# A change to a kernel

A Trainium2 kernel in raw Bass for eight cores. Each change is traced through the code before it is run; then its result is given, and at the end why.

## The inputs

From the reference program:

~~~python
kernel_name = 'mk_macaron_d1_jaxref_1024_391525'
def setup_inputs(seed: int = 0):
    np.random.seed(seed)
    _w = jnp.asarray
    def _L0_attn_setup():
        import jax, jax.numpy as jnp
        import numpy as np
        H = 16
        WIN = 256
        key = jax.random.key(seed)
        k1, k2, k3, k4 = jax.random.split(key, 4)
        B, N, C = (2, 4096, 1024)
        x = jax.random.normal(k1, (B, N, C), dtype=jnp.float32)
        w_qkv = jax.random.normal(k2, (C, 3 * C), dtype=jnp.float32) * 0.02
        w_proj = jax.random.normal(k3, (C, C), dtype=jnp.float32) * 0.02
        b_proj = jax.random.normal(k4, (C,), dtype=jnp.float32) * 0.02
        return {'x': x, 'w_qkv': w_qkv, 'w_proj': w_proj, 'b_proj': b_proj}
    _L0_attn_in = _L0_attn_setup()
    def _L0_ffn_setup():
        import jax, jax.numpy as jnp
        import numpy as np
        B, S, H, E = (4, 2048, 1024, 8)
        key = jax.random.key(seed)
        k1, k2, k3 = jax.random.split(key, 3)
        scale_w = 1.0 / np.sqrt(H)
        return {'x': jax.random.normal(k1, (B, S, H), dtype=jnp.float32), 'router_w': jax.random.normal(k2, (H, E), dtype=jnp.float32) * scale_w, 'router_b': jnp.zeros((E,), dtype=jnp.float32), 'expert_w': jax.random.normal(k3, (E, H, H), dtype=jnp.float32) * scale_w, 'expert_b': jnp.zeros((E, H), dtype=jnp.float32)}
    _L0_ffn_in = _L0_ffn_setup()
    _d = {
        "L0_attn_x": _L0_attn_in["x"],
        "L0_attn_w_qkv": _L0_attn_in["w_qkv"],
        "L0_attn_w_proj": _L0_attn_in["w_proj"],
        "L0_attn_b_proj": _L0_attn_in["b_proj"],
        "L0_ffn_router_w": _L0_ffn_in["router_w"],
        "L0_ffn_router_b": _L0_ffn_in["router_b"],
        "L0_ffn_expert_w": _L0_ffn_in["expert_w"],
        "L0_ffn_expert_b": _L0_ffn_in["expert_b"],
    }
    _x0 = _d["L0_attn_x"]
    _d["L0_attn_x"] = jax.random.normal(jax.random.fold_in(jax.random.key(seed), 1), (32, 2048, 1024), dtype=_x0.dtype)
    del _x0
    return _d
~~~

## The kernel

This version passes the check below. Parts that the changes do not touch are left out, as marked.

~~~python
import numpy as np
import concourse.bass as bass
import concourse.mybir as mybir
from concourse.bass_utils import run_bass_kernel_spmd
F32 = mybir.dt.float32
BF16 = mybir.dt.bfloat16
U32 = mybir.dt.uint32
I32 = mybir.dt.int32
AF = mybir.ActivationFunctionType
ALU = mybir.AluOpType
AX = mybir.AxisListType
B_TOT, S, DM = 32, 2048, 1024
H, DH = 16, 64
NCORE = 8
NSEQ = B_TOT // NCORE
NB = S // 128
NBLK = NSEQ * NB
KC = DM // 128
NE = 8
EPS = 1e-5
NT = NSEQ * S
BAT = 4
NBAT = NBLK // BAT
NPAGE = NBLK + NE - 1
FAR = 1.0e9
LAG = 3
U0, U1 = -20, 4 * NBLK + 15
def chunks_of(b):
    return [c for c in range(3) if 0 <= b % NB + c - 1 < NB]
# ... lines 30 to 38 left out
        for half, at in ((0, LAG + 4), (1, LAG + 5)):
# ... lines 40 to 42 left out
UNITS = fill_units()
UNIT_AT = {(kind, which): i for i, (_, kind, which) in enumerate(UNITS)}
BY_ACT = [0]
BY_DVE = [0]
# ... lines 47 to 49 left out
def units_of(u):
    return [i for i, x in enumerate(UNITS) if x[0] == u]
STEP_UNITS = {u: units_of(u) for u in range(U0, U1)}
class Queue:
    def __init__(self, eng):
        self.e = eng
        self.seen = {}
    def wait_ge(self, sem, n):
        if n > self.seen.get(sem.name, 0):
            self.e.wait_ge(sem, n)
            self.seen[sem.name] = n
    def landed(self, sems, i):
        if i >= 0:
            self.wait_ge(sems[i % len(sems)], 16 * (i // len(sems) + 1))
    def landed_upto(self, sems, n):
        for j in range(len(sems)):
            done = len(range(j, n, len(sems)))
            self.wait_ge(sems[j], 16 * done)
class K:
    pass
def const_layout():
    at, out = 0, {}
    for name, n in (("desc", BAT * NE), ("tri", 72), ("p128", 1), ("evec", NE), ("eps", 1),
                    ("ln2", 1), ("zero", 1)):
        out[name] = (at, at + n)
        at += n
    return out, at
CONST, NCONST = const_layout()
def build_nc():
    nc = bass.Bass("TRN2", target_bir_lowering=False)
    k = K()
    k.x_d = nc.dram_tensor("x", [NT, DM], F32, kind="ExternalInput").ap()
    k.y_d = nc.dram_tensor("y", [NT, DM], F32, kind="ExternalOutput").ap()
    k.wqkv_d = nc.dram_tensor("wqkv", [128, KC, 3 * DM], F32, kind="ExternalInput").ap()
    k.wproj_d = nc.dram_tensor("wproj", [128, KC, DM], F32, kind="ExternalInput").ap()
    k.bproj_d = nc.dram_tensor("bproj", [1, DM], F32, kind="ExternalInput").ap()
    k.rw_d = nc.dram_tensor("rw", [128, KC, NE], F32, kind="ExternalInput").ap()
    k.rb_d = nc.dram_tensor("rb", [1, NE], F32, kind="ExternalInput").ap()
    k.ew_d = nc.dram_tensor("ew", [16, 128, NE, 512], F32, kind="ExternalInput").ap()
    k.eb_d = nc.dram_tensor("eb", [2, NE * 512], F32, kind="ExternalInput").ap()
    k.cf_d = nc.dram_tensor("cf", [128, NCONST], F32, kind="ExternalInput").ap()
    k.cb_d = nc.dram_tensor("cb", [128, 640], BF16, kind="ExternalInput").ap()
    k.xs_d = nc.dram_tensor("xs", [NPAGE * 128, DM], BF16, kind="ExternalOutput").ap()
    k.ys_d = nc.dram_tensor("ys", [NPAGE * 128, DM], BF16, kind="ExternalOutput").ap()
    k.x2_d = nc.dram_tensor("x2", [NT, DM], BF16, kind="ExternalOutput").ap()
    k.tab_d = nc.dram_tensor("tab", [2, 128], U32, kind="ExternalOutput").ap()
    held = []
    def sb(name, shape, dtype):
        t = nc.sbuf_tensor(name, shape, dtype)
        held.append(t)
        return t.__enter__()
    def drop(n):
        while len(held) > n:
            held.pop().__exit__(None, None, None)
    def sem(name):
        s = nc.semaphore(name)
        held.append(s)
        return s.__enter__()
    def sems(name, n):
        return [sem(f"{name}{i}") for i in range(n)]
    k.cf = sb("cf_sb", [128, NCONST], F32)
# ... lines 111 to 114 left out
    k.slot = sb("slot", [128, 2, NBLK], U32)
    k.gate = sb("gate", [128, 2, NBLK], F32)
    k.tabcol = sb("tabcol", [128, 2], U32)
    k.tabrow = sb("tabrow", [1, 2, 128], U32)
# ... lines 119 to 126 left out
    k.b4 = sb("b4", [128, 4], F32)
# ... lines 128 to 146 left out
    k.nmin = sb("nmin", [128, 4, 4], F32)
    k.sums = sb("sums", [128, 4, 4], F32)
    k.rec = sb("rec", [128, 4, 4], F32)
    shared = len(held)
    k.wk = [sb(f"wk{i}", [128, NE * 512], BF16) for i in range(16)]
    k.eb = [sb(f"eb{i}_sb", [128, NE * 512], BF16) for i in range(2)]
    k.xsT = sb("xsT", [128, 3, KC, 128], BF16)
    k.yst = sb("yst", [128, 3, DM], BF16)
    k.xa = sb("xa", [128, 3, DM], F32)
    k.xna = sb("xna", [128, 8, DM], BF16)
    k.xnaT = sb("xnaT", [128, 2, KC, 128], BF16)
    drop(len(held) - 3)
    k.x2c = sb("x2c", [128, 3, DM], BF16)
    k.yg = sb("yg", [128, 3, DM], BF16)
    k.yo = sb("yo", [128, 3, DM], F32)
    drop(shared)
    k.wqk = sb("wqk", [128, KC, 2 * DM], BF16)
    k.wv = sb("wv", [128, KC, DM], BF16)
    k.wp = sb("wp", [128, KC, DM], BF16)
    k.kT = sb("kT", [128, KC, 6 * 128], BF16)
    k.qT = sb("qT", [128, KC, 6 * 128], BF16)
    k.v = sb("vtok", [128, 8, DM], BF16)
    k.xnT = sb("xnT", [128, 2, KC, 256], BF16)
    k.p = sb("p", [128, 4, 4 * 384], BF16)
    k.pT = sb("pT", [128, 4, 12, 128], BF16)
    k.aT = sb("aT", [128, 2, KC, 128], BF16)
    k.x1 = sb("x1", [128, 8, DM], BF16)
    k.ysg = sb("ysg", [128, 2, DM], BF16)
    k.xb = sb("xb", [128, 2, DM], F32)
    k.xn2 = sb("xn2", [128, 2, DM], BF16)
    k.xn3 = sb("xn3", [128, 8, DM], BF16)
    k.xn3T = sb("xn3T", [128, 2, KC, 128], BF16)
    drop(shared)
    ps = nc.psum_tensor("PS", [128, 4096], F32)
    held.append(ps)
    k.ps = ps.__enter__()
    k.s_c = sems("const", 5)
    k.s_eb = sems("expert_bias", 2)
    k.s_wk = sems("expert_w", 16)
# ... lines 186 to 190 left out
    k.s_ys = sems("ys_out", 3)
    k.s_tab = sems("tab", 4)
    k.s_g = sems("ysg_in", 2)
    k.s_xb = sems("xb_in", 2)
    k.s_x2T = sems("xn2_T", 2)
    k.s_x3T = sems("xn3_T", 2)
    k.s_pT = sems("p_T", 4)
    k.s_x2o = sems("x2_out", 4)
    k.s_x2i = sems("x2_in", 3)
    k.s_yg = sems("yg_in", 3)
    k.s_y = sems("y_out", 3)
    k.s_mv = sems("ln_stats", 3)
    k.s_inv = sems("ln_inv", 3)
    k.s_xn = sems("ln_done", 3)
    k.s_lg = sem("logits")
    k.s_ls = sem("logits_shifted")
    k.s_ex = sem("router_exp")
    k.s_oh = sem("one_hot")
    k.s_rk = sem("ranks")
    k.s_rt = sem("slots")
    k.s_te = sem("table")
    k.s_xl = sem("experts_done")
    k.s_bias = sem("bias_added")
    k.s_yc = sem("combined")
    k.s_x1 = sem("x1")
    k.s_xbp = sem("x1_bproj")
    k.s_u = sem("unit")
    k.s_ua = sem("unit_evicted_act")
    k.s_ud = sem("unit_evicted_dve")
    k.s_s = sem("score")
    k.s_m = sem("score_least")
    k.s_e = sem("score_exp")
    k.s_pn = sem("p_normed")
    k.s_pv = sem("pv")
# ... lines 225 to 232 left out
    return nc
def bank(k, i, off=0, width=512):
    return k.ps[:, 512 * i + off:512 * i + off + width]
def cf(k, name, p=128):
    a, b = CONST[name]
    return k.cf[0:p, a:b]
def logit_cols(m):
    return 512 * (m % 2 if m < NBAT else 7)
def rank_cols(m):
    return 512 * (2 + m % 2) if m < NBAT else 512 * 7 + 256
def pages_after(b):
    return min(NPAGE, BAT * (b // BAT + 1) + NE - 1)
def combine_plan():
    plan, done = [[] for _ in range(NPAGE)], 0
    for i in range(NPAGE):
        while done < NBLK and (pages_after(done) + 2 <= i or i == NPAGE - 1):
            plan[i].append(done)
            done += 1
            if i < NPAGE - 1:
                break
    return plan
COMBINE = combine_plan()
class ExpertOffsets:
    def __init__(self, eng):
        self.e = eng
        self.reg = eng.alloc_register("expert")
    def load(self, entry):
        self.e.reg_load(self.reg, entry)
        return self.e.snap(self.reg, min_val=0, max_val=(NE - 1) * 512)
    def give_back(self, v, aps):
        for ap in aps:
            self.e.free_register(bass.RegisterHandle(self.e.lower_ap(ap).regref, self.e.engine))
        self.e.free_register(self.e.lower_val(v * 2))
        self.e.free_register(v.val)
def tensor_program(q, k):
    t = q.e
    def logits(m, b, src):
        j = b % BAT
        if j == 0:
            q.wait_ge(k.s_rt, m - 1 if m < NBAT else m)
        at = logit_cols(m) + NE * j
        for kk in range(KC):
            i = t.matmul(k.ps[:, at:at + NE], src[:, kk, :], k.rw[:, kk, :], start=(kk == 0), stop=(kk == KC - 1))
        i.then_inc(k.s_lg, 1)
    def ranks(m):
        q.wait_ge(k.s_oh, m + 1)
        q.wait_ge(k.s_rt, m - 1)
        at = rank_cols(m)
        oh = k.oh[:, m % 2, :, :]
        tri, ones = k.cb[:, 0:128], k.cb[:, 128:256]
# ... lines 283 to 289 left out
    offsets = ExpertOffsets(t)
    def experts(c):
        q.landed(k.s_tab[2 * c + 1:2 * c + 2], 0)
        v = offsets.load(k.tabrow[0:1, c, 0:1])
        for i in range(NPAGE):
            q.landed(k.s_xsT, c * NPAGE + i)
            if i == 0:
                for j in range(16):
                    q.wait_ge(k.s_wk[j], 16 * (c + 1))
            n = c * NPAGE + i
            q.wait_ge(k.s_bias, 2 * (n - 3) + 2)
            aps = [k.wk[j][:, bass.ds(v, 512)] for j in range(16)]
            ahead = None
            for kk in range(KC):
# ... lines 304 to 306 left out
                if kk == 3 and i + 1 < NPAGE:
                    ahead = offsets.load(k.tabrow[0:1, c, i + 1:i + 2])
            m.then_inc(k.s_xl, 1)
            offsets.give_back(v, aps)
            v = ahead
    def scores(u, pair):
# ... lines 313 to 328 left out
        for at, n, j in runs:
# ... lines 330 to 336 left out
        for sub in range(2):
            at = 512 * (2 * pair + sub) + 128 * side[0]
            out = bass.AP(k.ps, at, [[4096, 128], [256, w // 128], [1, 128]])
            m = t.matmul(out, k.cb[:, 256:384], k.cb[:, a:a + w], start=False, stop=True, skip_group_check=True)
        m.then_inc(k.s_s, 1)
    def unit(i):
        _, kind, which = UNITS[i]
# ... lines 344 to 365 left out
        else:
# ... lines 367 to 369 left out
            for kk in range(KC):
                m = t.matmul(bank(k, out), k.aT[:, b % 2, kk, :], k.wp[:, kk, 512 * half:512 * half + 512],
                             start=(kk == 0), stop=(kk == KC - 1))
        m.then_inc(k.s_u, 1)
    def pv(u):
        b, qd = u // 4, u % 4
# ... lines 376 to 378 left out
        for pair in range(2):
            for j, c in enumerate(ch):
                for sub in range(2):
                    h = 4 * qd + 2 * pair + sub
                    at = 512 * 4 + 256 * (u % 2) + 128 * pair
                    m = t.matmul(k.ps[64 * sub:64 * sub + 64, at:at + 128], k.v[:, (b + c - 1) % 8, 64 * h:64 * h + 64],
                                 k.pT[:, u % 4, (2 * pair + sub) * len(ch) + j, :],
                                 start=(j == 0), stop=(j == len(ch) - 1))
        m.then_inc(k.s_pv, 1)
    for i in range(5):
        q.landed(k.s_c[i:i + 1], 0)
# ... lines 390 to 415 left out
def vector_program(q, k):
    v = q.e
    turn = [0]
    def stats(which, n, src):
        j = turn[0] = 1 - turn[0]
        v.bn_stats(k.mv6[:, j, 0:6], src[:, 0:512])
        v.bn_stats(k.mv6[:, j, 6:12], src[:, 512:1024])
        v.drain()
        q.wait_ge(k.s_inv[which] if which else k.s_xn[0], n - 1)
        v.bn_aggr(k.mva[:, which, n % 2, :], k.mv6[:, j, :]).then_inc(k.s_mv[which], 1)
    def norm(which, n, out, src):
        q.wait_ge(k.s_inv[which], n + 1)
        v.tensor_scalar(out, src, k.mva[:, which, n % 2, 0:1], k.inv[:, which, n % 2, :],
                        op0=ALU.subtract, op1=ALU.mult).then_inc(k.s_xn[which], 1)
    def route_reset():
        for x in (k.cnt, k.lim, k.cur, k.lc, k.nxt, k.te):
            v.memset(x[:, :], 0.0)
        v.drain()
    def bat(ap, n=BAT):
        p, f = ap.ap[0], ap.ap[-1]
        return bass.AP(ap.tensor, ap.offset, [list(p), [0, n], list(f)])
    def per(ap, n=NE):
        p, f = ap.ap[0], ap.ap[-1]
        return bass.AP(ap.tensor, ap.offset, [list(p), list(f), [0, n]])
    def route1(m):
        lg, oh = k.lg[:, m % 2, :, :], k.oh[:, m % 2, :, :]
        desc = cf(k, "desc")
        q.wait_ge(k.s_lg, BAT * (m + 1))
        q.wait_ge(k.s_ex, m - 1)
        at = logit_cols(m)
# ... lines 446 to 448 left out
        v.drain()
        v.tensor_tensor(lg, lg, per(k.b4[:, :]), op=ALU.subtract).then_inc(k.s_ls, 1)
        v.drain()
        v.scalar_tensor_tensor(k.key[:, :, :], lg, 0.0, desc, op0=ALU.is_ge, op1=ALU.mult)
        v.drain()
        v.tensor_reduce(k.b4[:, :], k.key[:, :, :], axis=AX.X, op=ALU.max)
        v.drain()
        v.tensor_tensor(oh, desc, per(k.b4[:, :]), op=ALU.is_equal).then_inc(k.s_oh, 1)
    def route2(m):
        c, j0 = m // NBAT, BAT * (m % NBAT)
        ex, oh = k.ex[:, m % 2, :, :], k.oh[:, m % 2, :, :]
        q.wait_ge(k.s_rk, m + 1)
        at = rank_cols(m)
# ... lines 462 to 471 left out
        v.tensor_tensor(k.pm[:, :, :], bat(k.ni[:, :], NE + 1), cf(k, "tri"), op=ALU.mult)
# ... lines 473 to 479 left out
        v.tensor_scalar(k.e8[:, 1, :], k.nb[:, 0:NE], cf(k, "p128"), None, op0=ALU.is_le)
# ... lines 481 to 483 left out
        v.scalar_tensor_tensor(k.e8[:, 1, :], k.e8[:, 0, :], cf(k, "p128"), k.e8[:, 1, :], op0=ALU.is_gt, op1=ALU.mult)
# ... lines 485 to 492 left out
        v.tensor_tensor(k.lc[:, :], k.lim[:, :], k.cur[:, :], op=ALU.add)
        v.drain()
        v.tensor_reduce(k.sf[:, :], k.s4[:, :, :], axis=AX.X, op=ALU.add)
        q.wait_ge(k.s_ex, m + 1)
        v.tensor_reduce(k.b4[:, :], ex, axis=AX.X, op=ALU.add)
        v.drain()
        v.tensor_copy(k.slot[:, c, j0:j0 + BAT], k.sf[:, :])
        v.reciprocal(k.gate[:, c, j0:j0 + BAT], k.b4[:, :]).then_inc(k.s_rt, 1)
    def table(c):
        v.tensor_tensor(k.te[:, :], k.te[:, :], cf(k, "evec"), op=ALU.mult)
        v.drain()
        v.tensor_reduce(k.tf[:, :], k.te[:, :], axis=AX.X, op=ALU.add)
        v.drain()
        v.tensor_copy(k.tabcol[:, c:c + 1], k.tf[:, :]).then_inc(k.s_te, 1)
    offsets = ExpertOffsets(v)
    def bias(c, i):
        n = c * NPAGE + i
        at = offsets.load(k.tabrow[0:1, c, i:i + 1])
        aps = [k.eb[half][:, bass.ds(at, 512)] for half in range(2)]
        q.wait_ge(k.s_xl, n + 1)
        q.landed(k.s_ys, n - 3)
        for half in range(2):
            v.tensor_tensor(k.yst[:, n % 3, 512 * half:512 * half + 512], bank(k, 2 * (n % 3) + half), aps[half],
                            op=ALU.add).then_inc(k.s_bias, 1)
        offsets.give_back(at, aps)
    def combine(b):
        q.landed(k.s_x2i, b)
        q.landed(k.s_yg, b)
        q.landed(k.s_y, b - 3)
        v.scalar_tensor_tensor(k.yo[:, b % 3, :], k.yg[:, b % 3, :], k.gate[:, 1, b:b + 1], k.x2c[:, b % 3, :],
                               op0=ALU.mult, op1=ALU.add).then_inc(k.s_yc, 1)
    def row_min(u, pair):
        w = 128 * len(chunks_of(u // 4))
        q.wait_ge(k.s_s, 2 * u + pair + 1)
        v.tensor_reduce(k.nmin[:, u % 4, 2 * pair:2 * pair + 2],
                        bass.AP(k.ps, 1024 * pair, [[4096, 128], [512, 2], [1, w]]),
                        axis=AX.X, op=ALU.min).then_inc(k.s_m, 1)
    def recip(u):
        q.wait_ge(k.s_e, 4 * u + 4)
        v.reciprocal(k.rec[:, u % 4, :], k.sums[:, u % 4, :])
        v.drain()
        w = 128 * len(chunks_of(u // 4))
        for h in range(4):
            x = k.p[:, u % 4, w * h:w * (h + 1)]
            m = v.tensor_scalar(x, x, k.rec[:, u % 4, h:h + 1], None, op0=ALU.mult)
        m.then_inc(k.s_pn, 1)
    def first_residual(b):
        q.landed(k.s_g, b)
        q.landed(k.s_xb, b)
        q.landed(k.s_x2o, b - 8)
        v.scalar_tensor_tensor(k.x1[:, b % 8, :], k.ysg[:, b % 2, :], k.gate[:, 0, b:b + 1], k.xb[:, b % 2, :],
                               op0=ALU.mult, op1=ALU.add).then_inc(k.s_x1, 1)
        v.drain()
        stats(1, b, k.x1[:, b % 8, :])
    def second_residual(b, half):
        i = UNIT_AT[("proj", (b, half))]
        q.wait_ge(k.s_u, i + 1)
        q.wait_ge(k.s_xbp, b + 1)
        x = k.x1[:, b % 8, 512 * half:512 * half + 512]
        v.tensor_tensor(x, x, bank(k, 5 + i % 2), op=ALU.add).then_inc(k.s_ud, 1)
    for i in range(5):
        q.landed(k.s_c[i:i + 1], 0)
    route_reset()
    for b in range(NBLK + 3):
        if b < NBLK:
            q.landed(k.s_xa, b)
            stats(0, b, k.xa[:, b % 3, :])
        if b >= 5 and b % 4 == 1:
            route1(b // 4 - 1)
        if b >= 6 and b % 4 == 2:
            route2(b // 4 - 1)
    v.drain()
    table(0)
    q.landed(k.s_eb[0:1], 0)
    q.landed(k.s_eb[1:2], 0)
    q.landed(k.s_tab[1:2], 0)
    for i in range(NPAGE):
        bias(0, i)
    v.drain()
    route_reset()
    for u in range(U0, U1):
# ... lines 574 to 577 left out
        for half, at in ((0, LAG + 5), (1, LAG + 6)):
# ... lines 579 to 598 left out
        if (u - 27) % 16 == 0 and 0 <= (u - 27) // 16 < NBAT:
            route2(NBAT + (u - 27) // 16)
    v.drain()
    table(1)
    q.wait_ge(k.s_eb[0], 32)
    q.wait_ge(k.s_eb[1], 32)
    q.landed(k.s_tab[3:4], 0)
    for i in range(NPAGE):
        bias(1, i)
        for b in COMBINE[i]:
            combine(b)
def scalar_program(q, k):
    a = q.e
    def ln_inv(which, n):
        j = n % 2
        q.wait_ge(k.s_mv[which], n + 1)
        a.activation(k.lnv[:, which, j, :], k.mva[:, which, j, 1:2], AF.Ln, bias=cf(k, "eps"), scale=1.0)
        a.drain()
        q.wait_ge(k.s_xn[which], n - 1)
        a.activation(k.inv[:, which, j, :], k.lnv[:, which, j, :], AF.Exp, bias=cf(k, "zero"),
                     scale=-0.5).then_inc(k.s_inv[which], 1)
    def norm0(b):
        j = b % 2
        a.activation(k.nmi[:, j, 0:1], k.mva[:, 0, j, 0:1], AF.Copy, bias=0.0, scale=-1.0)
        a.drain()
        a.activation(k.nmi[:, j, 1:2], k.nmi[:, j, 0:1], AF.Copy, bias=0.0, scale=k.inv[:, 0, j, :])
        a.drain()
        q.landed(k.s_sc[0], b - 8)
        q.landed(k.s_xaT, b - 8)
        a.activation(k.xna[:, b % 8, :], k.xa[:, b % 3, :], AF.Identity, bias=k.nmi[:, j, 1:2],
                     scale=k.inv[:, 0, j, :]).then_inc(k.s_xn[0], 1)
    def router_exp(m):
        q.wait_ge(k.s_ls, m + 1)
        q.wait_ge(k.s_rt, m - 1)
        a.activation(k.ex[:, m % 2, :, :], k.lg[:, m % 2, :, :], AF.Exp, bias=cf(k, "ln2"), scale=1.0).then_inc(k.s_ex, 1)
    def store_ys(c, i):
        n = c * NPAGE + i
        q.wait_ge(k.s_bias, 2 * n + 2)
        a.dma_start(k.ys_d[128 * i:128 * i + 128, :], k.yst[:, n % 3, :]).then_inc(k.s_ys[n % 3], 16)
    def store_y(b):
        q.wait_ge(k.s_yc, b + 1)
        a.dma_start(k.y_d[128 * b:128 * b + 128, :], k.yo[:, b % 3, :]).then_inc(k.s_y[b % 3], 16)
    def exp(u, h):
        w = 128 * len(chunks_of(u // 4))
        q.wait_ge(k.s_m, 2 * u + h // 2 + 1)
        q.landed(k.s_pT, u - 4)
        a.activation(k.p[:, u % 4, w * h:w * (h + 1)], bank(k, h, 0, w), AF.Exp, bias=k.nmin[:, u % 4, h:h + 1],
                     scale=-1.0, accum_out=k.sums[:, u % 4, h:h + 1]).then_inc(k.s_e, 1)
    def evict(i):
        _, kind, which = UNITS[i]
        if kind == "proj":
            return
        q.wait_ge(k.s_u, i + 1)
        src = bank(k, 5 + i % 2)
        if kind == "v":
            b, half = which
            q.wait_ge(k.s_pv, 4 * (b - 6))
            a.copy(k.v[:, b % 8, 512 * half:512 * half + 512], src).then_inc(k.s_ua, 1)
            return
        g, j = which
        f = 2 * (j // 2)
        at = 256 * (g % 3)
        if j % 2 == 0:
            a.activation(k.qT[:, f:f + 2, at:at + 256], src, AF.Copy, bias=0.0, scale=-0.125).then_inc(k.s_ua, 1)
        else:
            a.copy(k.kT[:, f:f + 2, at:at + 256], src).then_inc(k.s_ua, 1)
    def evict_pv(u):
        b, half = u // 4, u % 4 // 2
        q.wait_ge(k.s_pv, u + 1)
        if b >= 2:
            q.wait_ge(k.s_u, UNIT_AT[("proj", (b - 2, 1))] + 1)
        a.copy(k.aT[:, b % 2, 4 * half:4 * half + 4, :], bank(k, 4)).then_inc(k.s_at, 1)
    for i in range(5):
        q.landed(k.s_c[i:i + 1], 0)
    for b in range(NBLK + 3):
        if b < NBLK:
            ln_inv(0, b)
            norm0(b)
        if b >= 5 and b % 4 == 1:
            router_exp(b // 4 - 1)
    for i in range(NPAGE):
        store_ys(0, i)
    for u in range(U0, U1):
        here = STEP_UNITS[u]
        if 0 <= u < 4 * NBLK:
# ... lines 684 to 694 left out
        for i in here[1:]:
            evict(i)
        if (u - LAG) % 2 == 1 and 0 <= u - LAG < 4 * NBLK:
            evict_pv(u - LAG)
        if (u - 25) % 16 == 0 and 0 <= (u - 25) // 16 < NBAT:
            router_exp(NBAT + (u - 25) // 16)
    for i in range(NPAGE):
        store_ys(1, i)
        for b in COMBINE[i]:
            store_y(b)
def gpsimd_program(q, k):
    p = q.e
    def expert_weights(c, j):
        p.dma_start(k.wk[j][:, :], k.ew_d[j]).then_inc(k.s_wk[j], 16)
    def expert_biases(c):
        for j in range(2):
            p.dma_start(k.eb[j][:, :], k.eb_d[j:j + 1, :].partition_broadcast(128)).then_inc(k.s_eb[j], 16)
    def scatter(c, b, src):
        p.indirect_dma_start(k.xs_d, bass.IndirectOffsetOnAxis(k.slot[:, c, b:b + 1], 0), src,
                             None).then_inc(k.s_sc[c][b % 8], 16)
    def gather(c, b, dst, sems):
        p.indirect_dma_start(dst, None, k.ys_d,
                             bass.IndirectOffsetOnAxis(k.slot[:, c, b:b + 1], 0)).then_inc(sems[b % len(sems)], 16)
    def add_bproj(b):
        q.wait_ge(k.s_xn[1], b + 1)
        x = k.x1[:, b % 8, :]
        p.tensor_tensor(x, x, k.bproj[:, :], op=ALU.add).then_inc(k.s_xbp, 1)
    p.dma_start(k.rw[:, :, :], k.rw_d).then_inc(k.s_c[2], 16)
    p.dma_start(k.bproj[:, :], k.bproj_d[0:1, :].partition_broadcast(128)).then_inc(k.s_c[3], 16)
    expert_weights(0, 0)
    for m in range(NBAT):
        if m + 1 < 16:
            expert_weights(0, m + 1)
        if m == 0:
            expert_biases(0)
        q.wait_ge(k.s_rt, m + 1)
        for b in range(BAT * m, BAT * (m + 1)):
            scatter(0, b, k.xna[:, b % 8, :])
    q.wait_ge(k.s_xl, NPAGE)
    p.dma_start(k.wqk[:, :, 0:DM], k.wqkv_d[:, :, 0:DM]).then_inc(k.s_wb[0], 16)
    p.dma_start(k.wqk[:, :, DM:2 * DM], k.wqkv_d[:, :, DM:2 * DM]).then_inc(k.s_wb[1], 16)
    q.landed_upto(k.s_ys, NPAGE)
    for u in range(U0 - 8, U1):
        if (u + 28) % 4 == 0 and 0 <= (u + 28) // 4 < NBLK:
            b = (u + 28) // 4
            q.wait_ge(k.s_x1, b - 1)
            gather(0, b, k.ysg[:, b % 2, :], k.s_g)
            if b == 1:
                p.dma_start(k.wv[:, :, :], k.wqkv_d[:, :, 2 * DM:3 * DM]).then_inc(k.s_wb[2], 16)
            if b == 2:
                p.dma_start(k.wp[:, :, :], k.wproj_d).then_inc(k.s_wb[3], 16)
        if (u + 18) % 4 == 0 and 0 <= (u + 18) // 4 < NBLK:
            add_bproj((u + 18) // 4)
        if (u - 28) % 16 == 0 and 0 <= (u - 28) // 16 < NBAT:
            m = (u - 28) // 16
            q.wait_ge(k.s_rt, NBAT + m + 1)
            for b in range(BAT * m, BAT * (m + 1)):
                scatter(1, b, k.xn3[:, b % 8, :])
    q.wait_ge(k.s_u, len(UNITS))
    q.wait_ge(k.s_rk, 2 * NBAT)
    q.landed_upto(k.s_sc[1], NBLK)
    q.landed_upto(k.s_x2o, NBLK)
    for j in range(16):
        expert_weights(1, j)
    expert_biases(1)
    for b in range(NBLK):
        q.landed_upto(k.s_ys, NPAGE + pages_after(b))
        q.wait_ge(k.s_yc, b - 2)
        gather(1, b, k.yg[:, b % 3, :], k.s_yg)
def sync_program(q, k):
    y = q.e
    def load_xa(b):
        q.wait_ge(k.s_xn[0], b - 2)
        y.dma_start(k.xa[:, b % 3, :], k.x_d[128 * b:128 * b + 128, :]).then_inc(k.s_xa[b % 3], 16)
    def table(c):
        q.wait_ge(k.s_te, c + 1)
        y.dma_start(k.tab_d[c, :], k.tabcol[:, c:c + 1]).then_inc(k.s_tab[2 * c], 16)
        q.landed(k.s_tab[2 * c:2 * c + 1], 0)
        y.dma_start(k.tabrow[0:1, c, :], k.tab_d[c:c + 1, :]).then_inc(k.s_tab[2 * c + 1], 16)
    def page(c, i):
        n = c * NPAGE + i
        q.wait_ge(k.s_xl, n - 2)
        y.dma_start_transpose(k.xsT[:, n % 3, :, :], k.xs_d[128 * i:128 * i + 128, :]).then_inc(k.s_xsT[n % 3], 16)
    def load_xb(b):
        q.wait_ge(k.s_x1, b - 1)
        y.dma_start(k.xb[:, b % 2, :], k.x_d[128 * b:128 * b + 128, :]).then_inc(k.s_xb[b % 2], 16)
    def turn_xn2(b):
        g = b // 2
        q.wait_ge(k.s_xn[1], b + 1)
        if g >= 2:
            q.wait_ge(k.s_u, UNIT_AT[("qk", (g - 2, 7))] + 1)
        y.dma_start_transpose(k.xnT[:, g % 2, :, 128 * (b % 2):128 * (b % 2) + 128],
                              k.xn2[:, b % 2, :]).then_inc(k.s_x2T[b % 2], 16)
    def turn_xn3(b):
        q.wait_ge(k.s_xn[2], b + 1)
        q.wait_ge(k.s_lg, NBLK + b - 1)
        y.dma_start_transpose(k.xn3T[:, b % 2, :, :], k.xn3[:, b % 8, :]).then_inc(k.s_x3T[b % 2], 16)
    def turn_p(u):
        n = len(chunks_of(u // 4))
        q.wait_ge(k.s_pn, u + 1)
        q.wait_ge(k.s_pv, u - 3)
        y.dma_start_transpose(k.pT[:, u % 4, 0:4 * n, :], k.p[:, u % 4, 0:512 * n]).then_inc(k.s_pT[u % 4], 16)
    def store_x2(b):
        q.wait_ge(k.s_ud, 2 * b + 2)
        y.dma_start(k.x2_d[128 * b:128 * b + 128, :], k.x1[:, b % 8, :]).then_inc(k.s_x2o[b % 4], 16)
    y.dma_start(k.cf[:, :], k.cf_d).then_inc(k.s_c[0], 16)
    y.dma_start(k.cb[:, :], k.cb_d).then_inc(k.s_c[1], 16)
    y.dma_start(k.rb[:, :], k.rb_d[0:1, :].partition_broadcast(128)).then_inc(k.s_c[4], 16)
    load_xa(0)
    load_xa(1)
    for b in range(NBLK):
        if b + 2 < NBLK:
# ... lines 807 to 810 left out
    table(0)
    q.landed_upto(k.s_sc[0], NBLK)
    for i in range(NPAGE):
        page(0, i)
    q.wait_ge(k.s_xl, NPAGE)
    q.landed_upto(k.s_ys, NPAGE)
    for u in range(U0 - 8, U1):
        if (u + 28) % 4 == 0 and 0 <= (u + 28) // 4 < NBLK:
            load_xb((u + 28) // 4)
        if (u + 18) % 4 == 0 and 0 <= (u + 18) // 4 < NBLK:
            turn_xn2((u + 18) // 4)
        if (u - 10) % 4 == 0 and 0 <= (u - 10) // 4 < NBLK:
            store_x2((u - 10) // 4)
        if 0 <= u - 1 < 4 * NBLK:
# ... lines 825 to 827 left out
    table(1)
    q.landed_upto(k.s_sc[1], NBLK)
    q.landed_upto(k.s_x2o, NBLK)
    q.wait_ge(k.s_u, len(UNITS))
    q.wait_ge(k.s_rk, 2 * NBAT)
    def load_x2(b):
        if b < NBLK:
            q.wait_ge(k.s_yc, b - 2)
            y.dma_start(k.x2c[:, b % 3, :], k.x2_d[128 * b:128 * b + 128, :]).then_inc(k.s_x2i[b % 3], 16)
    for b in range(3):
        load_x2(b)
    for i in range(NPAGE + 3):
        if i < NPAGE:
            page(1, i)
        if 3 <= i:
            for b in COMBINE[i - 3]:
                load_x2(b + 3)
    q.landed_upto(k.s_y, NBLK)
def _pm_kf(w):
    f = w.shape[1]
    return np.ascontiguousarray(w.reshape(KC, 128, f).transpose(1, 0, 2))
def _pm_ew(w):
    return np.ascontiguousarray(
        w.reshape(NE, KC, 128, 2, 512).transpose(1, 3, 2, 0, 4).reshape(16, 128, NE, 512))
def _consts():
    import ml_dtypes
    r = np.arange(128)
    cfa = np.zeros((128, NCONST), np.float32)
    def put(name, x):
        a, b = CONST[name]
        cfa[:, a:b] = x
    put("desc", np.tile(np.arange(NE, 0, -1), BAT)[None, :])
    tri = np.ones((NE + 1, NE))
    tri[:NE] = np.arange(NE)[:, None] > np.arange(NE)[None, :]
    put("tri", tri.reshape(1, -1))
    put("p128", 128.0 * r[:, None])
    put("evec", 512.0 * np.arange(NE)[None, :])
    put("eps", EPS)
    put("ln2", np.log(2.0))
    cba = np.ones((128, 640), np.float32)
    cba[:, 0:128] = r[:, None] < r[None, :]
    cba[:, 256:384] = np.eye(128)
    cba[:, 384:512] = np.where(r[:, None] <= r[None, :], 0.0, FAR)
    cba[:, 512:640] = np.where(r[:, None] >= r[None, :], 0.0, FAR)
    return cfa, cba.astype(ml_dtypes.bfloat16)
def kernel(L0_attn_x, L0_attn_w_qkv, L0_attn_w_proj, L0_attn_b_proj,
           L0_ffn_router_w, L0_ffn_router_b, L0_ffn_expert_w, L0_ffn_expert_b):
    x = np.asarray(L0_attn_x, dtype=np.float32)
    cfa, cba = _consts()
    eb = np.asarray(L0_ffn_expert_b, dtype=np.float32).reshape(NE, 2, 512)
    w = {
# ... lines 879 to 884 left out
        "eb": np.ascontiguousarray(eb.transpose(1, 0, 2)).reshape(2, NE * 512),
        "cf": cfa, "cb": cba,
    }
    nc = build_nc()
    in_maps = [{"x": np.ascontiguousarray(x[NSEQ * c:NSEQ * (c + 1)].reshape(-1, DM)), **w}
               for c in range(NCORE)]
    res = run_bass_kernel_spmd(nc, in_maps, core_ids=list(range(NCORE)))
    out = np.concatenate([np.asarray(r["y"]).reshape(NSEQ, S, DM) for r in res.results], axis=0)
    return out.astype(np.float32)
~~~

## The check

Each version is built for the chip and then run in the instruction-level simulator with its race detector on. The run must end, and the outputs must be finite and agree with the reference within bounds. A version can fail by a data race, a semaphore race, a deadlock, NaN or inf, wrong values, a read of memory that it has not written, or a refusal by the build. The simulator fills memory that was never written with NaN and refuses most reads of bytes that still belong to an earlier tile.

## Change 1, to the kernel above

~~~diff
--- before.py
+++ after.py
@@ -69,7 +69,7 @@
     pass
 def const_layout():
     at, out = 0, {}
-    for name, n in (("desc", BAT * NE), ("tri", 72), ("p128", 1), ("evec", NE), ("eps", 1),
+    for name, n in (("desc", BAT * NE), ("tri", 72), ("p128", 1), ("evec", NE), ("eps", 1), ("none", NPAGE), ("tok", 2 * NBLK),
                     ("ln2", 1), ("zero", 1)):
         out[name] = (at, at + n)
         at += n
@@ -79,7 +79,7 @@
     nc = bass.Bass("TRN2", target_bir_lowering=False)
     k = K()
     k.x_d = nc.dram_tensor("x", [NT, DM], F32, kind="ExternalInput").ap()
-    k.y_d = nc.dram_tensor("y", [NT, DM], F32, kind="ExternalOutput").ap()
+    k.y_d = nc.dram_tensor("y", [NT + 512, DM], F32, kind="ExternalOutput").ap()
     k.wqkv_d = nc.dram_tensor("wqkv", [128, KC, 3 * DM], F32, kind="ExternalInput").ap()
     k.wproj_d = nc.dram_tensor("wproj", [128, KC, DM], F32, kind="ExternalInput").ap()
     k.bproj_d = nc.dram_tensor("bproj", [1, DM], F32, kind="ExternalInput").ap()
@@ -91,7 +91,10 @@
     k.cb_d = nc.dram_tensor("cb", [128, 640], BF16, kind="ExternalInput").ap()
     k.xs_d = nc.dram_tensor("xs", [NPAGE * 128, DM], BF16, kind="ExternalOutput").ap()
     k.ys_d = nc.dram_tensor("ys", [NPAGE * 128, DM], BF16, kind="ExternalOutput").ap()
-    k.x2_d = nc.dram_tensor("x2", [NT, DM], BF16, kind="ExternalOutput").ap()
+    k.x2_d = nc.dram_tensor("x2", [NT + 512, DM], BF16, kind="ExternalOutput").ap()
+    k.meta_d = nc.dram_tensor("meta", [NPAGE * 128, 2], F32, kind="ExternalOutput").ap()
+    k.wkc_d = nc.dram_tensor("wkc", [16, 128, NE * 512], BF16, kind="ExternalOutput").ap()
+    k.ebc_d = nc.dram_tensor("ebc", [2, 128, NE * 512], BF16, kind="ExternalOutput").ap()
     k.tab_d = nc.dram_tensor("tab", [2, 128], U32, kind="ExternalOutput").ap()
     held = []
     def sb(name, shape, dtype):
@@ -147,6 +150,8 @@
     k.nmin = sb("nmin", [128, 4, 4], F32)
     k.sums = sb("sums", [128, 4, 4], F32)
     k.rec = sb("rec", [128, 4, 4], F32)
+    k.meta = sb("meta_sb", [128, NBLK, 2], F32)
+    k.mz = sb("meta_zero", [128, 2 * NPAGE], F32)
     shared = len(held)
     k.wk = [sb(f"wk{i}", [128, NE * 512], BF16) for i in range(16)]
     k.eb = [sb(f"eb{i}_sb", [128, NE * 512], BF16) for i in range(2)]
@@ -155,25 +160,28 @@
     k.xa = sb("xa", [128, 3, DM], F32)
     k.xna = sb("xna", [128, 8, DM], BF16)
     k.xnaT = sb("xnaT", [128, 2, KC, 128], BF16)
-    drop(len(held) - 3)
-    k.x2c = sb("x2c", [128, 3, DM], BF16)
-    k.yg = sb("yg", [128, 3, DM], BF16)
+    drop(len(held) - 4)
+    k.x2g = sb("x2g", [128, 4, DM], BF16)
+    k.z = sb("z", [128, 3, DM], F32)
     k.yo = sb("yo", [128, 3, DM], F32)
+    k.mt = sb("mt", [128, NPAGE, 2], F32)
+    k.me = sb("me", [128, NPAGE], F32)
+    k.ix = sb("ix", [128, NPAGE], U32)
     drop(shared)
     k.wqk = sb("wqk", [128, KC, 2 * DM], BF16)
     k.wv = sb("wv", [128, KC, DM], BF16)
+    k.xnT = sb("xnT", [128, 2, KC, 256], BF16)
     k.wp = sb("wp", [128, KC, DM], BF16)
     k.kT = sb("kT", [128, KC, 6 * 128], BF16)
     k.qT = sb("qT", [128, KC, 6 * 128], BF16)
     k.v = sb("vtok", [128, 8, DM], BF16)
-    k.xnT = sb("xnT", [128, 2, KC, 256], BF16)
     k.p = sb("p", [128, 4, 4 * 384], BF16)
     k.pT = sb("pT", [128, 4, 12, 128], BF16)
     k.aT = sb("aT", [128, 2, KC, 128], BF16)
+    k.xn2 = sb("xn2", [128, 2, DM], BF16)
     k.x1 = sb("x1", [128, 8, DM], BF16)
     k.ysg = sb("ysg", [128, 2, DM], BF16)
     k.xb = sb("xb", [128, 2, DM], F32)
-    k.xn2 = sb("xn2", [128, 2, DM], BF16)
     k.xn3 = sb("xn3", [128, 8, DM], BF16)
     k.xn3T = sb("xn3T", [128, 2, KC, 128], BF16)
     drop(shared)
@@ -196,8 +204,14 @@
     k.s_x3T = sems("xn3_T", 2)
     k.s_pT = sems("p_T", 4)
     k.s_x2o = sems("x2_out", 4)
-    k.s_x2i = sems("x2_in", 3)
-    k.s_yg = sems("yg_in", 3)
+    k.s_mz = sem("meta_zero")
+    k.s_mzo = sem("meta_cleared")
+    k.s_ms = sems("meta_out", 8)
+    k.s_mt = sems("meta_in", 3)
+    k.s_wc = sems("expert_copy", 18)
+    k.s_x2g = sems("x2_gathered", 4)
+    k.s_ix = sem("page_tokens")
+    k.s_z = sem("x2_with_bias")
     k.s_y = sems("y_out", 3)
     k.s_mv = sems("ln_stats", 3)
     k.s_inv = sems("ln_inv", 3)
@@ -211,7 +225,6 @@
     k.s_te = sem("table")
     k.s_xl = sem("experts_done")
     k.s_bias = sem("bias_added")
-    k.s_yc = sem("combined")
     k.s_x1 = sem("x1")
     k.s_xbp = sem("x1_bproj")
     k.s_u = sem("unit")
@@ -240,18 +253,7 @@
     return 512 * (m % 2 if m < NBAT else 7)
 def rank_cols(m):
     return 512 * (2 + m % 2) if m < NBAT else 512 * 7 + 256
-def pages_after(b):
-    return min(NPAGE, BAT * (b // BAT + 1) + NE - 1)
-def combine_plan():
-    plan, done = [[] for _ in range(NPAGE)], 0
-    for i in range(NPAGE):
-        while done < NBLK and (pages_after(done) + 2 <= i or i == NPAGE - 1):
-            plan[i].append(done)
-            done += 1
-            if i < NPAGE - 1:
-                break
-    return plan
-COMBINE = combine_plan()
+GROUPS = [(0, 8), (8, 40), (40, NPAGE)]
 class ExpertOffsets:
     def __init__(self, eng):
         self.e = eng
@@ -497,7 +499,8 @@
         v.tensor_reduce(k.b4[:, :], ex, axis=AX.X, op=ALU.add)
         v.drain()
         v.tensor_copy(k.slot[:, c, j0:j0 + BAT], k.sf[:, :])
-        v.reciprocal(k.gate[:, c, j0:j0 + BAT], k.b4[:, :]).then_inc(k.s_rt, 1)
+        gate = k.gate[:, 0, j0:j0 + BAT] if c == 0 else k.meta[:, j0:j0 + BAT, 1]
+        v.reciprocal(gate, k.b4[:, :]).then_inc(k.s_rt, 1)
     def table(c):
         v.tensor_tensor(k.te[:, :], k.te[:, :], cf(k, "evec"), op=ALU.mult)
         v.drain()
@@ -505,9 +508,9 @@
         v.drain()
         v.tensor_copy(k.tabcol[:, c:c + 1], k.tf[:, :]).then_inc(k.s_te, 1)
     offsets = ExpertOffsets(v)
-    def bias(c, i):
-        n = c * NPAGE + i
-        at = offsets.load(k.tabrow[0:1, c, i:i + 1])
+    def bias(i):
+        n = i
+        at = offsets.load(k.tabrow[0:1, 0, i:i + 1])
         aps = [k.eb[half][:, bass.ds(at, 512)] for half in range(2)]
         q.wait_ge(k.s_xl, n + 1)
         q.landed(k.s_ys, n - 3)
@@ -515,12 +518,33 @@
             v.tensor_tensor(k.yst[:, n % 3, 512 * half:512 * half + 512], bank(k, 2 * (n % 3) + half), aps[half],
                             op=ALU.add).then_inc(k.s_bias, 1)
         offsets.give_back(at, aps)
-    def combine(b):
-        q.landed(k.s_x2i, b)
-        q.landed(k.s_yg, b)
-        q.landed(k.s_y, b - 3)
-        v.scalar_tensor_tensor(k.yo[:, b % 3, :], k.yg[:, b % 3, :], k.gate[:, 1, b:b + 1], k.x2c[:, b % 3, :],
-                               op0=ALU.mult, op1=ALU.add).then_inc(k.s_yc, 1)
+    def tokens(g):
+        a, b = GROUPS[g]
+        q.landed(k.s_mt[g:g + 1], 0)
+        v.scalar_tensor_tensor(k.me[:, a:b], k.mt[:, a:b, 0], 0.5, cf(k, "none")[:, a:b], op0=ALU.is_le, op1=ALU.mult)
+        v.drain()
+        v.scalar_tensor_tensor(k.ix[:, a:b], k.mt[:, a:b, 0], -1.0, k.me[:, a:b], op0=ALU.add,
+                               op1=ALU.add).then_inc(k.s_ix, 1)
+    def gated_bias(i):
+        at = offsets.load(k.tabrow[0:1, 1, i:i + 1])
+        aps = [k.eb[half][:, bass.ds(at, 512)] for half in range(2)]
+        q.landed(k.s_x2g, i)
+        q.wait_ge(k.s_bias, 2 * (NPAGE + i - 3) + 2)
+        for half in range(2):
+            h = slice(512 * half, 512 * half + 512)
+            m = v.scalar_tensor_tensor(k.z[:, i % 3, h], aps[half], k.mt[:, i, 1:2], k.x2g[:, i % 4, h],
+                                       op0=ALU.mult, op1=ALU.add)
+        m.then_inc(k.s_z, 1)
+        offsets.give_back(at, aps)
+    def finish(i):
+        n = NPAGE + i
+        q.wait_ge(k.s_xl, n + 1)
+        q.wait_ge(k.s_z, i + 1)
+        q.landed(k.s_y, i - 3)
+        for half in range(2):
+            h = slice(512 * half, 512 * half + 512)
+            v.scalar_tensor_tensor(k.yo[:, i % 3, h], bank(k, 2 * (n % 3) + half), k.mt[:, i, 1:2], k.z[:, i % 3, h],
+                                   op0=ALU.mult, op1=ALU.add).then_inc(k.s_bias, 1)
     def row_min(u, pair):
         w = 128 * len(chunks_of(u // 4))
         q.wait_ge(k.s_s, 2 * u + pair + 1)
@@ -552,6 +576,8 @@
         v.tensor_tensor(x, x, bank(k, 5 + i % 2), op=ALU.add).then_inc(k.s_ud, 1)
     for i in range(5):
         q.landed(k.s_c[i:i + 1], 0)
+    v.memset(k.mz[:, :], 0.0).then_inc(k.s_mz, 1)
+    v.tensor_copy(k.meta[:, :, :], cf(k, "tok"))
     route_reset()
     for b in range(NBLK + 3):
         if b < NBLK:
@@ -567,7 +593,7 @@
     q.landed(k.s_eb[1:2], 0)
     q.landed(k.s_tab[1:2], 0)
     for i in range(NPAGE):
-        bias(0, i)
+        bias(i)
     v.drain()
     route_reset()
     for u in range(U0, U1):
@@ -603,10 +629,15 @@
     q.wait_ge(k.s_eb[0], 32)
     q.wait_ge(k.s_eb[1], 32)
     q.landed(k.s_tab[3:4], 0)
+    tokens(0)
+    gated_bias(0)
     for i in range(NPAGE):
-        bias(1, i)
-        for b in COMBINE[i]:
-            combine(b)
+        if i == 2:
+            tokens(1)
+            tokens(2)
+        if i + 1 < NPAGE:
+            gated_bias(i + 1)
+        finish(i)
 def scalar_program(q, k):
     a = q.e
     def ln_inv(which, n):
@@ -631,13 +662,10 @@
         q.wait_ge(k.s_ls, m + 1)
         q.wait_ge(k.s_rt, m - 1)
         a.activation(k.ex[:, m % 2, :, :], k.lg[:, m % 2, :, :], AF.Exp, bias=cf(k, "ln2"), scale=1.0).then_inc(k.s_ex, 1)
-    def store_ys(c, i):
-        n = c * NPAGE + i
+    def store_ys(i):
+        n = i
         q.wait_ge(k.s_bias, 2 * n + 2)
         a.dma_start(k.ys_d[128 * i:128 * i + 128, :], k.yst[:, n % 3, :]).then_inc(k.s_ys[n % 3], 16)
-    def store_y(b):
-        q.wait_ge(k.s_yc, b + 1)
-        a.dma_start(k.y_d[128 * b:128 * b + 128, :], k.yo[:, b % 3, :]).then_inc(k.s_y[b % 3], 16)
     def exp(u, h):
         w = 128 * len(chunks_of(u // 4))
         q.wait_ge(k.s_m, 2 * u + h // 2 + 1)
@@ -677,7 +705,7 @@
         if b >= 5 and b % 4 == 1:
             router_exp(b // 4 - 1)
     for i in range(NPAGE):
-        store_ys(0, i)
+        store_ys(i)
     for u in range(U0, U1):
         here = STEP_UNITS[u]
         if 0 <= u < 4 * NBLK:
@@ -698,39 +726,52 @@
             evict_pv(u - LAG)
         if (u - 25) % 16 == 0 and 0 <= (u - 25) // 16 < NBAT:
             router_exp(NBAT + (u - 25) // 16)
-    for i in range(NPAGE):
-        store_ys(1, i)
-        for b in COMBINE[i]:
-            store_y(b)
 def gpsimd_program(q, k):
     p = q.e
-    def expert_weights(c, j):
+    def expert_weights(j):
         p.dma_start(k.wk[j][:, :], k.ew_d[j]).then_inc(k.s_wk[j], 16)
-    def expert_biases(c):
+    def expert_biases():
         for j in range(2):
             p.dma_start(k.eb[j][:, :], k.eb_d[j:j + 1, :].partition_broadcast(128)).then_inc(k.s_eb[j], 16)
+    def weights_again(js):
+        for j in js:
+            p.dma_start(k.wk[j][:, :], k.wkc_d[j]).then_inc(k.s_wk[j], 16)
     def scatter(c, b, src):
         p.indirect_dma_start(k.xs_d, bass.IndirectOffsetOnAxis(k.slot[:, c, b:b + 1], 0), src,
                              None).then_inc(k.s_sc[c][b % 8], 16)
-    def gather(c, b, dst, sems):
-        p.indirect_dma_start(dst, None, k.ys_d,
-                             bass.IndirectOffsetOnAxis(k.slot[:, c, b:b + 1], 0)).then_inc(sems[b % len(sems)], 16)
+    def gather_ys(b):
+        p.indirect_dma_start(k.ysg[:, b % 2, :], None, k.ys_d,
+                             bass.IndirectOffsetOnAxis(k.slot[:, 0, b:b + 1], 0)).then_inc(k.s_g[b % 2], 16)
+    def scatter_meta(b):
+        p.indirect_dma_start(k.meta_d, bass.IndirectOffsetOnAxis(k.slot[:, 1, b:b + 1], 0), k.meta[:, b, :],
+                             None).then_inc(k.s_ms[b % 8], 16)
+    def gather_x2(i):
+        q.wait_ge(k.s_ix, 1 + sum(a <= i for a, _ in GROUPS[1:]))
+        q.wait_ge(k.s_z, i - 3)
+        p.indirect_dma_start(k.x2g[:, i % 4, :], None, k.x2_d,
+                             bass.IndirectOffsetOnAxis(k.ix[:, i:i + 1], 0)).then_inc(k.s_x2g[i % 4], 16)
+    def scatter_y(i):
+        q.wait_ge(k.s_bias, 2 * (NPAGE + i) + 2)
+        p.indirect_dma_start(k.y_d, bass.IndirectOffsetOnAxis(k.ix[:, i:i + 1], 0), k.yo[:, i % 3, :],
+                             None).then_inc(k.s_y[i % 3], 16)
     def add_bproj(b):
         q.wait_ge(k.s_xn[1], b + 1)
         x = k.x1[:, b % 8, :]
         p.tensor_tensor(x, x, k.bproj[:, :], op=ALU.add).then_inc(k.s_xbp, 1)
     p.dma_start(k.rw[:, :, :], k.rw_d).then_inc(k.s_c[2], 16)
     p.dma_start(k.bproj[:, :], k.bproj_d[0:1, :].partition_broadcast(128)).then_inc(k.s_c[3], 16)
-    expert_weights(0, 0)
+    expert_weights(0)
     for m in range(NBAT):
         if m + 1 < 16:
-            expert_weights(0, m + 1)
+            expert_weights(m + 1)
         if m == 0:
-            expert_biases(0)
+            expert_biases()
         q.wait_ge(k.s_rt, m + 1)
         for b in range(BAT * m, BAT * (m + 1)):
             scatter(0, b, k.xna[:, b % 8, :])
     q.wait_ge(k.s_xl, NPAGE)
+    for j in range(18):
+        q.landed(k.s_wc[j:j + 1], 0)
     p.dma_start(k.wqk[:, :, 0:DM], k.wqkv_d[:, :, 0:DM]).then_inc(k.s_wb[0], 16)
     p.dma_start(k.wqk[:, :, DM:2 * DM], k.wqkv_d[:, :, DM:2 * DM]).then_inc(k.s_wb[1], 16)
     q.landed_upto(k.s_ys, NPAGE)
@@ -738,29 +779,43 @@
         if (u + 28) % 4 == 0 and 0 <= (u + 28) // 4 < NBLK:
             b = (u + 28) // 4
             q.wait_ge(k.s_x1, b - 1)
-            gather(0, b, k.ysg[:, b % 2, :], k.s_g)
+            gather_ys(b)
             if b == 1:
                 p.dma_start(k.wv[:, :, :], k.wqkv_d[:, :, 2 * DM:3 * DM]).then_inc(k.s_wb[2], 16)
             if b == 2:
                 p.dma_start(k.wp[:, :, :], k.wproj_d).then_inc(k.s_wb[3], 16)
         if (u + 18) % 4 == 0 and 0 <= (u + 18) // 4 < NBLK:
             add_bproj((u + 18) // 4)
+        if u == 4 * NBLK - 12:
+            q.wait_ge(k.s_u, UNIT_AT[("qk", (NBLK // 2 - 1, 7))] + 1)
+            weights_again(range(0, 7))
+        if u == 4 * NBLK + 1:
+            q.wait_ge(k.s_s, 8 * NBLK)
+            weights_again((9, 10, 11))
+        if u == 4 * NBLK + 4:
+            q.wait_ge(k.s_pv, 4 * NBLK)
+            weights_again((12, 13, 14, 15))
+            p.dma_start(k.eb[0][:, :], k.ebc_d[0]).then_inc(k.s_eb[0], 16)
+        if u == 4 * NBLK + 6:
+            q.wait_ge(k.s_u, len(UNITS))
+            weights_again((7, 8))
+            p.dma_start(k.eb[1][:, :], k.ebc_d[1]).then_inc(k.s_eb[1], 16)
         if (u - 28) % 16 == 0 and 0 <= (u - 28) // 16 < NBAT:
             m = (u - 28) // 16
             q.wait_ge(k.s_rt, NBAT + m + 1)
             for b in range(BAT * m, BAT * (m + 1)):
                 scatter(1, b, k.xn3[:, b % 8, :])
-    q.wait_ge(k.s_u, len(UNITS))
+                q.wait_ge(k.s_mzo, 16)
+                q.landed(k.s_ms, b - 8)
+                scatter_meta(b)
     q.wait_ge(k.s_rk, 2 * NBAT)
     q.landed_upto(k.s_sc[1], NBLK)
     q.landed_upto(k.s_x2o, NBLK)
-    for j in range(16):
-        expert_weights(1, j)
-    expert_biases(1)
-    for b in range(NBLK):
-        q.landed_upto(k.s_ys, NPAGE + pages_after(b))
-        q.wait_ge(k.s_yc, b - 2)
-        gather(1, b, k.yg[:, b % 3, :], k.s_yg)
+    for i in range(NPAGE + 3):
+        if i < NPAGE:
+            gather_x2(i)
+        if i >= 3:
+            scatter_y(i - 3)
 def sync_program(q, k):
     y = q.e
     def load_xa(b):
@@ -800,6 +855,8 @@
     y.dma_start(k.cf[:, :], k.cf_d).then_inc(k.s_c[0], 16)
     y.dma_start(k.cb[:, :], k.cb_d).then_inc(k.s_c[1], 16)
     y.dma_start(k.rb[:, :], k.rb_d[0:1, :].partition_broadcast(128)).then_inc(k.s_c[4], 16)
+    q.wait_ge(k.s_mz, 1)
+    y.dma_start(k.meta_d.rearrange("(p a) c -> p (a c)", p=128), k.mz[:, :]).then_inc(k.s_mzo, 16)
     load_xa(0)
     load_xa(1)
     for b in range(NBLK):
@@ -812,8 +869,16 @@
     q.landed_upto(k.s_sc[0], NBLK)
     for i in range(NPAGE):
         page(0, i)
+        if i < 16:
+            q.wait_ge(k.s_wk[i], 16)
+            y.dma_start(k.wkc_d[i], k.wk[i][:, :]).then_inc(k.s_wc[i], 16)
+        elif i < 18:
+            q.wait_ge(k.s_eb[i - 16], 16)
+            y.dma_start(k.ebc_d[i - 16], k.eb[i - 16][:, :]).then_inc(k.s_wc[i], 16)
     q.wait_ge(k.s_xl, NPAGE)
     q.landed_upto(k.s_ys, NPAGE)
+    for j in range(18):
+        q.landed(k.s_wc[j:j + 1], 0)
     for u in range(U0 - 8, U1):
         if (u + 28) % 4 == 0 and 0 <= (u + 28) // 4 < NBLK:
             load_xb((u + 28) // 4)
@@ -830,19 +895,13 @@
     q.landed_upto(k.s_x2o, NBLK)
     q.wait_ge(k.s_u, len(UNITS))
     q.wait_ge(k.s_rk, 2 * NBAT)
-    def load_x2(b):
-        if b < NBLK:
-            q.wait_ge(k.s_yc, b - 2)
-            y.dma_start(k.x2c[:, b % 3, :], k.x2_d[128 * b:128 * b + 128, :]).then_inc(k.s_x2i[b % 3], 16)
-    for b in range(3):
-        load_x2(b)
-    for i in range(NPAGE + 3):
-        if i < NPAGE:
-            page(1, i)
-        if 3 <= i:
-            for b in COMBINE[i - 3]:
-                load_x2(b + 3)
-    q.landed_upto(k.s_y, NBLK)
+    q.landed_upto(k.s_ms, NBLK)
+    for g, (a, b) in enumerate(GROUPS):
+        y.dma_start(k.mt[:, a:b, :],
+                    k.meta_d[128 * a:128 * b, :].rearrange("(n p) c -> p n c", p=128)).then_inc(k.s_mt[g], 16)
+    for i in range(NPAGE):
+        page(1, i)
+    q.landed_upto(k.s_y, NPAGE)
 def _pm_kf(w):
     f = w.shape[1]
     return np.ascontiguousarray(w.reshape(KC, 128, f).transpose(1, 0, 2))
@@ -863,6 +922,10 @@
     put("p128", 128.0 * r[:, None])
     put("evec", 512.0 * np.arange(NE)[None, :])
     put("eps", EPS)
+    put("none", NT + 1 + r[:, None] + 128 * (np.arange(NPAGE)[None, :] % 4))
+    tok = np.zeros((128, NBLK, 2))
+    tok[:, :, 0] = r[:, None] + 128 * np.arange(NBLK)[None, :] + 1
+    put("tok", tok.reshape(128, -1))
     put("ln2", np.log(2.0))
     cba = np.ones((128, 640), np.float32)
     cba[:, 0:128] = r[:, None] < r[None, :]
@@ -889,5 +952,5 @@
     in_maps = [{"x": np.ascontiguousarray(x[NSEQ * c:NSEQ * (c + 1)].reshape(-1, DM)), **w}
                for c in range(NCORE)]
     res = run_bass_kernel_spmd(nc, in_maps, core_ids=list(range(NCORE)))
-    out = np.concatenate([np.asarray(r["y"]).reshape(NSEQ, S, DM) for r in res.results], axis=0)
+    out = np.concatenate([np.asarray(r["y"])[:NT].reshape(NSEQ, S, DM) for r in res.results], axis=0)
     return out.astype(np.float32)
~~~

### Trace

1. Hunks in order.
- `const_layout` gains `none` (71 columns) and `tok` (128 columns).
- `y_d` and `x2_d` grow by 512 rows; `meta_d`, `wkc_d`, `ebc_d` are new.
- SBUF: `meta` and `mz` are new. The last-phase overlay becomes `x2g`, `z`, `yo`, `mt`, `me`, `ix`. `xnT` and `xn2` move in the attention overlay.
- Semaphores: `s_x2i`, `s_yg`, `s_yc` go; `s_mz`, `s_mzo`, `s_ms`, `s_mt`, `s_wc`, `s_x2g`, `s_ix`, `s_z` come.
- `COMBINE` gives way to `GROUPS`.
- Vector: the second gate goes to `meta`; `tokens`, `gated_bias`, `finish` replace the second `bias` and `combine`.
- Scalar: the second stores go.
- GpSimd: weights reload early from `wkc_d`; token metadata is scattered, x2 gathered and y scattered by page.
- Sync: clears `meta_d`, copies weights out, loads `mt`.
- Host: new constants and the `[:NT]` slice.

2. Byte map of the shared region. Experts: `wk[j]` at 8192j, `eb` at 131072 and 139264, `xsT` 147456 to 153600; then `drop(len(held) - 4)` releases `yst`, `xa`, `xna`, `xnaT`. Last phase: `x2g` 153600 to 161792, `z` to 174080, `yo` to 186368, `mt` to 186936, `ix` ends at 187516. Attention: `wqk` 0, `wv` 32768, `xnT` 49152, `wp` 57344, `kT` 73728, `qT` 86016, `v` 98304, `p` 114688, `pT` 126976, `aT` 139264, `xn2` 143360, `x1` 147456, `ysg` 163840, `xb` 167936, `xn3` 176128, `xn3T` 192512, end 196608 as before. Persistent growth is 796 + 512 + 568 bytes, which is small.

3. Do the early reloads overwrite live attention data?
- `range(0, 7)` covers bytes 0 to 57344: `wqk`, `wv`, `xnT`. The wait is on `UNIT_AT[("qk", (NBLK // 2 - 1, 7))] + 1`. The readers are qk and v units, so v of blocks 62 and 63 must precede that unit. The order in `fill_units` is left out. One printed line bears on it: `turn_xn2` reuses a slot of `xnT` behind `("qk", (g - 2, 7))` only, which treats that unit as the last reader of its group. Nothing printed contradicts it.
- (9, 10, 11) is 73728 to 98304, exactly `kT` and `qT`. `s_s` rises twice per u, 512 = `8 * NBLK`: all scores.
- (12 to 15) and `eb[0]` span 98304 to 139264: `v`, `p`, `pT`. All 256 `s_pv` are in; pv follows the `turn_p` transposes that read `p`.
- (7, 8) is `wp`; `eb[1]` is `aT` and `xn2`. The wait is all units, so projections are finished, and the last `xn2` transposes fed qk units already counted.
The sets match the map to the byte; the v order stays as the unseen part.

4. Does GpSimd blocking at u = 244, 257, 260, 262 stall its own producers? Before 244 it issued the gather of block 63 (u = 224), `add_bproj(63)` (u = 234) and scatters through m = 13 (u = 236), blocks up to 55. With eight `xn3` slots, blocks up to 63 may proceed on those. m = 14 and m = 15 come at 252 and 268; no score, pv or projection needs them. No cycle.

5. Are the bf16 copies valid? Sync waits `s_wk[i]` 16, stores to `wkc_d[i]`, increments `s_wc[i]`. GpSimd waits all 18 before loading `wqk`, so neither the overlay nor the later reload precedes the copy. Sync waits them too before `xb`. The tensor queue's `16 * (c + 1)` and Vector's `s_eb` 32 still count two loads each; second loads are issued after the first landed.

6. Metadata. `mz` is [128, 142] and `meta_d` viewed with p = 128 is 71 rows of 2: equal. Memset increments `s_mz`, Sync stores after it, GpSimd waits `s_mzo` 16 before the first `scatter_meta`. Vector waits constants on other queues that need nothing from Vector, so startup is free of a cycle. `tok` reaches `meta` by `tensor_copy`, flat against [64, 2]; the flat `cf(k, "tri")` against `k.pm` is a printed operand pair of the same kind with equal counts. `route_reset` drains after it. Gates overwrite column 1 before `s_rt`, and GpSimd waits `NBAT + m + 1`. Eight `s_ms` semaphores with `b - 8` keep one DMA in flight each.

7. Loads and indices. Sync waits all `s_ms`, all second scatters, `s_x2o`, units and ranks before `mt`, so `xn3` under it is dead. Token t gives `me` = 0 and `ix` = t. An empty slot gives `me` = 8193 + r + 128·(i % 4) and `ix` one less, 8192 to 8703, inside 8704 rows. A drain separates `me` from `ix`. `tokens(1)` and `tokens(2)` come at i = 2, before any use of `mt[8]`; `gather_x2(8)` waits `s_ix` 2 and page 40 waits 3.

8. Last-phase rings. `gather_x2(i)` waits `s_z` i - 3, meaning `gated_bias(i - 4)` read that x2g slot. `gated_bias(i)` waits both increments of `finish(i - 3)` before replacing `z`; at i = 0 the count is 138 of 142 already made. `finish(i)` waits `s_z` i + 1 and y(i - 3). GpSimd issues gather(i), then scatter_y(i - 3). At i = 10, finish(10) needs scatter_y(7), issued after gather(10), which needs gated_bias(6); all earlier. gated_bias(11) needs gather(11), which follows scatter_y(7), needing finish(7). The tail issues scatter_y(68) to (70), and Sync waits 71. No deadlock.

9. Could dummy rows of `y_d` collide? Pages i and i + 4 share them. finish(i + 3) waited for y(i), and scatter_y(i + 4) waits for finish(i + 4), later on Vector. Ordered; within a page r differs.

10. PSUM. n = 71 starts in banks 4 and 5. Experts wait `s_tab`, which follows the last route and hence all evictions. `finish` makes two `s_bias` increments per page, as `2 * (n - 3) + 2` expects. Its one PSUM input with SBUF `z` meets the Trainium skill's PSUM page, which allows Vector one tensor input from PSUM.

11. Unwritten bytes: rows 8192 onward of `x2_d` are gathered though never stored. They reach only dummy `y` rows, which `[:NT]` removes. Is that read itself refused? `xs_d` has 9088 rows for 8192 tokens, and page transposes already read 896 rows that no first-pass scatter writes, in an output tensor of the same kind. Real rows stay apart, since matmul columns are separate tokens.

12. Values: x2 + gate·bias + gate·product equals the earlier sum, with no bf16 rounding of the expert output. Each real token is one page row, so `y` is fully written.

13. Weighing: no certain fault appears. The riskiest access is the reload of `wk[4]` to `wk[6]` over `wv` and `xnT`, closed by the qk-unit wait, supported by the same guard in `turn_xn2`; second is the gather of unwritten dummy rows. The forecast is a pass.

Verdict before the run: it passes the check (chance of passing: 77 in 100).

### Result

The version passed the check. It also gave the right result on a Trainium2 chip.

## Why change 1 passed

A near version failed with a data race:

~~~text
RaceCondition: Single-core race (core 0)
WRITE(y) without proper synchronization with prior op WRITE(y) that updates y_out2 to 320, but this WRITE only waited on y_out2 >= 304. Both are SDMA packets (numbered per (queue, engine) ring, over the whole run, in the order their producers registered them): prior is packet #420 on SWDGE queue 0 (qPoolDynamic) engine 11; current is packet #422 on SWDGE queue 0 (qPoolDynamic) engine 11: same ring (engine 11), but no packet from #420 up to (not including) #422 carries DMB or WB, and a bit on the later packet itself orders nothing before it. Remedy: DMB or WB on the earlier packet (or one betwe [cut]
[cut]
~~~

From that version to this one (the hunks that bear on the fault; one other is left out):

~~~diff
--- before.py
+++ after.py
@@ -70,5 +70,5 @@
 def const_layout():
     at, out = 0, {}
-    for name, n in (("desc", BAT * NE), ("tri", 72), ("p128", 1), ("evec", NE), ("eps", 1), ("none", 1), ("tok", 2 * NBLK),
+    for name, n in (("desc", BAT * NE), ("tri", 72), ("p128", 1), ("evec", NE), ("eps", 1), ("none", NPAGE), ("tok", 2 * NBLK),
                     ("ln2", 1), ("zero", 1)):
         out[name] = (at, at + n)
@@ -80,5 +80,5 @@
     k = K()
     k.x_d = nc.dram_tensor("x", [NT, DM], F32, kind="ExternalInput").ap()
-    k.y_d = nc.dram_tensor("y", [NT + 128, DM], F32, kind="ExternalOutput").ap()
+    k.y_d = nc.dram_tensor("y", [NT + 512, DM], F32, kind="ExternalOutput").ap()
     k.wqkv_d = nc.dram_tensor("wqkv", [128, KC, 3 * DM], F32, kind="ExternalInput").ap()
     k.wproj_d = nc.dram_tensor("wproj", [128, KC, DM], F32, kind="ExternalInput").ap()
@@ -522,5 +522,5 @@
         a, b = GROUPS[g]
         q.landed(k.s_mt[g:g + 1], 0)
-        v.tensor_scalar(k.me[:, a:b], k.mt[:, a:b, 0], 0.5, cf(k, "none"), op0=ALU.is_le, op1=ALU.mult)
+        v.scalar_tensor_tensor(k.me[:, a:b], k.mt[:, a:b, 0], 0.5, cf(k, "none")[:, a:b], op0=ALU.is_le, op1=ALU.mult)
         v.drain()
         v.scalar_tensor_tensor(k.ix[:, a:b], k.mt[:, a:b, 0], -1.0, k.me[:, a:b], op0=ALU.add,
@@ -923,5 +923,5 @@
     put("evec", 512.0 * np.arange(NE)[None, :])
     put("eps", EPS)
-    put("none", NT + 1 + r[:, None])
+    put("none", NT + 1 + r[:, None] + 128 * (np.arange(NPAGE)[None, :] % 4))
     tok = np.zeros((128, NBLK, 2))
     tok[:, :, 0] = r[:, None] + 128 * np.arange(NBLK)[None, :] + 1
~~~

The weakest place is `scatter_y`. Every empty slot of a page is sent to a dummy row of `y_d`, so pages with empty slots can write the same rows. Two indirect DMAs on the GpSimd queue are not ordered by issue; the Trainium skill's DMA page says only the completion semaphore orders them.

The near version had one set of dummy rows: `put("none", NT + 1 + r[:, None])` with `NT + 128`. Its message names a prior `WRITE(y)` that raises `y_out2` to 320. That is the 20th increment on that semaphore, page 59. The current write had only 304 behind it, which is page 56. `finish` waits `q.landed(k.s_y, i - 3)`, so page 62 is the first held behind page 59; the current write is likely page 60 or 61 (the message does not give the page).

This version adds `128 * (np.arange(NPAGE)[None, :] % 4)`, so only pages a multiple of 4 apart share rows, the nearest being i and i + 4. `finish(i + 3)` waited for the scatter of page i, `finish(i + 4)` follows it on Vector, and `scatter_y(i + 4)` waits for that `s_bias` count. Indices run to 8703, inside 8704 rows. The collided rows are removed by `[:NT]`; no chip run of the near version is shown.

The trace in hindsight. The forecast was right. Step 9 decided it: pages i and i + 4 share dummy rows, and `q.landed(k.s_y, i - 3)` in `finish(i + 3)` orders them. Pages that shared rows without such an order were the very fault the near version had. Steps 4, 7 and 8 recount correctly. Step 3 rested on the left-out `fill_units` for the order of the last v units before the `wv` reload, and step 11 left the gather of unwritten x2 rows on an argument by likeness to `xs_d`. The pass settles both for the simulator, and the chip run gave the right result. Step 13 ranked the riskiest places as the weight reload and that gather; the near run shows that the dummy-row scatter was at least as exposed.

To carry over. When padded slots of an indirect scatter are sent to dummy rows, list which DMAs share a row and check that the later one waits for the earlier one's completion semaphore: the reuse distance of the rows must be at least the distance the semaphore waits enforce.
